# Three PSUM banks for the first image's row transposes, and the first weight product split into halves around them

A Trainium2 kernel in raw Bass, reviewed for correctness before it was run.

## The reference

~~~python
import numpy as np
import jax
import jax.numpy as jnp
def _softmax(x, axis=-1):
    return jax.nn.softmax(x, axis=axis)
def _gelu(x):
    return jax.nn.gelu(x, approximate=True)
def _silu(x):
    return jax.nn.silu(x)
def _sigmoid(x):
    return jax.nn.sigmoid(x)
def _layernorm(x, axis=-1, eps=1e-05):
    m = jnp.mean(x, axis=axis, keepdims=True)
    v = jnp.var(x, axis=axis, keepdims=True)
    return (x - m) / jnp.sqrt(v + eps)
def _scatter_add(tgt, idx, src, axis=0):
    return tgt.at[idx].add(src)
def _segment_sum(src, seg, n):
    return jax.ops.segment_sum(src, seg, n)
kernel_name = 'mk_conv_seq_d2_conv_nhwc512_r2_66afb5'
def setup_inputs(seed: int=0):
    np.random.seed(seed)
    _w = jnp.asarray
    def _rec_inputs():
        import jax
        import jax.numpy as jnp
        _gk = jax.random.key(seed)
        x = -0.0002928 + 1 * jax.random.normal(jax.random.fold_in(_gk, 1), (2, 32, 32, 256), jnp.float32)
        return x
    x = _rec_inputs()
    def _L0_conv_setup():
        import jax, jax.numpy as jnp
        import numpy as np
        GROUPS = 32
        EPS = 1e-05
        def group_norm(x, gamma, beta):
            B, H, W, C = x.shape
            xg = x.reshape(B, H, W, GROUPS, C // GROUPS)
            mean = xg.mean(axis=(1, 2, 4), keepdims=True)
            var = xg.var(axis=(1, 2, 4), keepdims=True)
            xn = ((xg - mean) * jax.lax.rsqrt(var + EPS)).reshape(B, H, W, C)
            return xn * gamma + beta
        def conv1x1(x, w, b):
            return jnp.einsum('bhwc,cd->bhwd', x, w) + b
        key = jax.random.key(seed)
        ks = jax.random.split(key, 10)
        C = 256
        s = 1.0 / np.sqrt(C)
        inp = {'x': jax.random.normal(ks[0], (2, 32, 32, C), dtype=jnp.float32), 'gamma': jnp.ones((C,), jnp.float32), 'beta': jnp.zeros((C,), jnp.float32), 'wq': jax.random.normal(ks[1], (C, C), jnp.float32) * s, 'bq': jnp.zeros((C,), jnp.float32), 'wk': jax.random.normal(ks[2], (C, C), jnp.float32) * s, 'bk': jnp.zeros((C,), jnp.float32), 'wv': jax.random.normal(ks[3], (C, C), jnp.float32) * s, 'bv': jnp.zeros((C,), jnp.float32), 'wp': jax.random.normal(ks[4], (C, C), jnp.float32) * s, 'bp': jnp.zeros((C,), jnp.float32)}
        return inp
    _L0_conv_all = _L0_conv_setup()
    _L0_conv_in = {k: v for k, v in _L0_conv_all.items() if k in ('gamma', 'beta', 'wq', 'bq', 'wk', 'bk', 'wv', 'bv', 'wp', 'bp')}
    del _L0_conv_all
    def _L1_conv_setup():
        import jax, jax.numpy as jnp
        import numpy as np
        GROUPS = 32
        EPS = 1e-06
        key = jax.random.key(seed)
        ks = jax.random.split(key, 6)
        B, H, W, C = (4, 32, 32, 256)
        s = 1.0 / np.sqrt(C)
        return {'inputs': jax.random.normal(ks[0], (B, H, W, C), dtype=jnp.float32), 'gn_gamma': jnp.ones((C,), dtype=jnp.float32), 'gn_beta': jnp.zeros((C,), dtype=jnp.float32), 'wq': jax.random.normal(ks[1], (C, C), dtype=jnp.float32) * s, 'bq': jnp.zeros((C,), dtype=jnp.float32), 'wk': jax.random.normal(ks[2], (C, C), dtype=jnp.float32) * s, 'bk': jnp.zeros((C,), dtype=jnp.float32), 'wv': jax.random.normal(ks[3], (C, C), dtype=jnp.float32) * s, 'bv': jnp.zeros((C,), dtype=jnp.float32), 'wo': jax.random.normal(ks[4], (C, C), dtype=jnp.float32) * s, 'bo': jnp.zeros((C,), dtype=jnp.float32)}
    _L1_conv_all = _L1_conv_setup()
    _L1_conv_in = {k: v for k, v in _L1_conv_all.items() if k in ('gn_gamma', 'gn_beta', 'wq', 'bq', 'wk', 'bk', 'wv', 'bv', 'wo', 'bo')}
    del _L1_conv_all
    return {'x': x, 'L0_conv_gamma': _L0_conv_in['gamma'], 'L0_conv_beta': _L0_conv_in['beta'], 'L0_conv_wq': _L0_conv_in['wq'], 'L0_conv_bq': _L0_conv_in['bq'], 'L0_conv_wk': _L0_conv_in['wk'], 'L0_conv_bk': _L0_conv_in['bk'], 'L0_conv_wv': _L0_conv_in['wv'], 'L0_conv_bv': _L0_conv_in['bv'], 'L0_conv_wp': _L0_conv_in['wp'], 'L0_conv_bp': _L0_conv_in['bp'], 'L1_conv_gn_gamma': _L1_conv_in['gn_gamma'], 'L1_conv_gn_beta': _L1_conv_in['gn_beta'], 'L1_conv_wq': _L1_conv_in['wq'], 'L1_conv_bq': _L1_conv_in['bq'], 'L1_conv_wk': _L1_conv_in['wk'], 'L1_conv_bk': _L1_conv_in['bk'], 'L1_conv_wv': _L1_conv_in['wv'], 'L1_conv_bv': _L1_conv_in['bv'], 'L1_conv_wo': _L1_conv_in['wo'], 'L1_conv_bo': _L1_conv_in['bo']}
def reference(x, L0_conv_gamma, L0_conv_beta, L0_conv_wq, L0_conv_bq, L0_conv_wk, L0_conv_bk, L0_conv_wv, L0_conv_bv, L0_conv_wp, L0_conv_bp, L1_conv_gn_gamma, L1_conv_gn_beta, L1_conv_wq, L1_conv_bq, L1_conv_wk, L1_conv_bk, L1_conv_wv, L1_conv_bv, L1_conv_wo, L1_conv_bo):
    import jax
    import jax.numpy as jnp
    def _L0_conv_ref(x, gamma, beta, wq, bq, wk, bk, wv, bv, wp, bp):
        import jax, jax.numpy as jnp
        import numpy as np
        GROUPS = 32
        EPS = 1e-05
        def group_norm(x, gamma, beta):
            B, H, W, C = x.shape
            xg = x.reshape(B, H, W, GROUPS, C // GROUPS)
            mean = xg.mean(axis=(1, 2, 4), keepdims=True)
            var = xg.var(axis=(1, 2, 4), keepdims=True)
            xn = ((xg - mean) * jax.lax.rsqrt(var + EPS)).reshape(B, H, W, C)
            return xn * gamma + beta
        def conv1x1(x, w, b):
            return jnp.einsum('bhwc,cd->bhwd', x, w) + b
        B, H, W, C = x.shape
        N = H * W
        xn = group_norm(x, gamma, beta)
        q = conv1x1(xn, wq, bq).reshape(B, N, C)
        k = conv1x1(xn, wk, bk).reshape(B, N, C)
        v = conv1x1(xn, wv, bv).reshape(B, N, C)
        scale = 1.0 / jnp.sqrt(jnp.asarray(C, x.dtype))
        scores = jnp.einsum('bnc,bmc->bnm', q, k) * scale
        attn = jax.nn.softmax(scores, axis=-1)
        out = jnp.einsum('bnm,bmc->bnc', attn, v).reshape(B, H, W, C)
        return conv1x1(out, wp, bp) + x
    def _L1_conv_ref(inputs, gn_gamma, gn_beta, wq, bq, wk, bk, wv, bv, wo, bo):
        import jax, jax.numpy as jnp
        import numpy as np
        GROUPS = 32
        EPS = 1e-06
        B, H, W, C = inputs.shape
        xg = inputs.astype(jnp.float32).reshape(B, H, W, GROUPS, C // GROUPS)
        mean = jnp.mean(xg, axis=(1, 2, 4), keepdims=True)
        var = jnp.var(xg, axis=(1, 2, 4), keepdims=True)
        xg = (xg - mean) * jax.lax.rsqrt(var + EPS)
        x = xg.reshape(B, H, W, C) * gn_gamma + gn_beta
        q = jnp.einsum('bhwc,cd->bhwd', x, wq) + bq
        k = jnp.einsum('bhwc,cd->bhwd', x, wk) + bk
        v = jnp.einsum('bhwc,cd->bhwd', x, wv) + bv
        N = H * W
        q = q.reshape(B, N, C) * (1.0 / jnp.sqrt(jnp.float32(C)))
        k = k.reshape(B, N, C)
        v = v.reshape(B, N, C)
        scores = jnp.einsum('bnc,bmc->bnm', q, k)
        attn = jax.nn.softmax(scores.astype(jnp.float32), axis=-1).astype(q.dtype)
        out = jnp.einsum('bmc,bnm->bnc', v, attn)
        out = out.reshape(B, H, W, C)
        out = jnp.einsum('bhwc,cd->bhwd', out, wo) + bo
        return out + inputs
    def _gn(v, G=32, eps=1e-05):
        B_, H_, W_, C_ = v.shape
        g = v.reshape(B_, H_, W_, G, C_ // G)
        m = jnp.mean(g, axis=(1, 2, 4), keepdims=True)
        s = jnp.var(g, axis=(1, 2, 4), keepdims=True)
        return ((g - m) / jnp.sqrt(s + eps)).reshape(v.shape)
    def _ln_c(v, eps=1e-06):
        m = jnp.mean(v, axis=-1, keepdims=True)
        s = jnp.var(v, axis=-1, keepdims=True)
        return (v - m) / jnp.sqrt(s + eps)
    def _ln_t(v, eps=1e-05):
        m = jnp.mean(v, axis=-1, keepdims=True)
        s = jnp.var(v, axis=-1, keepdims=True)
        return (v - m) / jnp.sqrt(s + eps)
    def _to_tokens(v):
        B_, H_, W_, C_ = v.shape
        return v.reshape(B_, H_ * W_, C_)
    def _from_tokens(t, like):
        return t.reshape(like.shape)
    x = _L0_conv_ref(x, L0_conv_gamma, L0_conv_beta, L0_conv_wq, L0_conv_bq, L0_conv_wk, L0_conv_bk, L0_conv_wv, L0_conv_bv, L0_conv_wp, L0_conv_bp)
    x = _L1_conv_ref(x, L1_conv_gn_gamma, L1_conv_gn_beta, L1_conv_wq, L1_conv_bq, L1_conv_wk, L1_conv_bk, L1_conv_wv, L1_conv_bv, L1_conv_wo, L1_conv_bo)
    return x
_drawn_inputs = setup_inputs
def setup_inputs(seed=0):
    import zlib
    import numpy as np
    out = dict(_drawn_inputs(seed))
    spreads = {'L0_conv_gamma': (1.0, 0.2),
     'L0_conv_beta': (0.0, 0.1),
     'L0_conv_bq': (0.0, 0.66),
     'L0_conv_bk': (0.0, 0.8),
     'L0_conv_bv': (0.0, 0.1),
     'L0_conv_bp': (0.0, 0.1),
     'L1_conv_gn_gamma': (1.0, 0.2),
     'L1_conv_gn_beta': (0.0, 0.1),
     'L1_conv_bq': (0.0, 0.8),
     'L1_conv_bk': (0.0, 0.8),
     'L1_conv_bv': (0.0, 0.1),
     'L1_conv_bo': (0.0, 0.1)}
    factors = {}
    for name, (base, spread) in spreads.items():
        noise = np.random.default_rng([zlib.crc32(name.encode()), seed]).standard_normal(out[name].shape)
        drawn = base * np.exp(spread * noise) if base else spread * noise
        out[name] = jnp.asarray(drawn.astype(out[name].dtype))
    for name, factor in factors.items():
        out[name] = (out[name] * factor).astype(out[name].dtype)
    return out
~~~

## The kernel before

This version passed the check below.

Parts that the change does not touch are left out, as marked.

~~~python
from contextlib import ExitStack
import concourse.bass as bass
from concourse import mybir
F32 = mybir.dt.float32
F32R = mybir.dt.float32r
ALU = mybir.AluOpType
ACT = mybir.ActivationFunctionType
AX_X = mybir.AxisListType.X
P = 128
GROUPS = 32
EPS = (1e-5, 1e-6)
BANK = 512
VECTORS = ("gamma", "beta", "bv", "bq", "bk", "bp")
WIDE = VECTORS[3:5]
def two_attention_layers(nc, x, layers, vectors, out):
    IMAGES, N, C = x.shape
    LAYERS = len(layers)
    UNITS = IMAGES * LAYERS
    KC = C // P
    NB = N // P
    HALVES = N // BANK
    CHUNKS = UNITS * HALVES
    QB = BANK // P
    SQ = 32
    BLOCKS = BANK // SQ
    QUARTERS = P // SQ
    BY_PE = 1
    BY_KEYS = 5
    W_COPIES = 2 * QUARTERS
    PER_GROUP = C // GROUPS
    WX = C + 2
    VX = 2 * C + 2
    SCALE = C ** -0.5
    NV = len(VECTORS)
    NR = NB // 2
    TQ = KC * HALVES
    RING = 7
    TILES = 12
    MOVED = 16 * QUARTERS * KC
    P_TILES = 16
# ... lines 41 to 44 left out
    def tile_of(c, kb):
        return (c * NB + kb) % TILES
    def exp_of(c, kb):
        return (c * NB + kb) % P_TILES
    ring_order = [("t", 0, h, k) for h in range(HALVES) for k in range(KC)]
    ring_order += [("S", 0, kb) for kb in range(NB)]
# ... lines 51 to 69 left out
    between = nc.dram_tensor("between", [IMAGES, N, C], F32, kind="Internal").ap()
    with ExitStack() as ctx:
        def sb(name, shape, dt=F32, stack=ctx):
            return stack.enter_context(nc.sbuf_tensor(name, shape, dt))
        def ps(name):
            return ctx.enter_context(nc.psum_tensor(name, [P, BANK], F32))
        def sem(name):
            return ctx.enter_context(nc.semaphore(name))
# ... lines 78 to 96 left out
        V = [sb(f"V{i}", [P, NB, VX], F32R) for i in range(2)]
        w_row = sb("w_row", [P, NB])
        R = sb("R", [P, BANK])
# ... lines 100 to 105 left out
        S = sb("S", [P, TILES, BANK])
        row_inv = sb("row_inv", [P, 2])
        bn = sb("bn", [P, KC, NR, 6])
        mv_turn = sb("mv_turn", [P, 2, SQ])
        turned = sb("turned", [P, 2, SQ])
# ... lines 111 to 120 left out
        with ExitStack() as early:
            w_raw = {(l, k): sb(f"w_{k}{l}", [P, KC, C], stack=early)
                     for l in range(LAYERS) for k in ("wq", "wk", "wv", "wp")}
            vec_rows = sb("vec_rows", [LAYERS * NV, C], stack=early)
            wide = sb("wide", [P, LAYERS, len(WIDE), C], stack=early)
            wqT = sb("wqT", [P, LAYERS, KC, C], stack=early)
            wkT_bk = sb("wkT_bk", [P, LAYERS, KC, C + 1], stack=early)
            wvT = sb("wvT", [P, LAYERS, KC, C], stack=early)
            products = sb("products", [P, LAYERS, NATT, C], stack=early)
        P_hi = sb("P_hi", [P, P_TILES, BANK], F32R)
        P_lo = sb("P_lo", [P, P_TILES, BANK], F32R)
        ring = [ps(f"ring{i}") for i in range(RING)]
        X = ps("X")
        def bank_of(*tile):
            return ring[ring_place[tile] % RING]
        ld_x = [[sem(f"ld_x{b}_{r}") for r in range(NR)] for b in range(IMAGES)]
        ld_w = {(l, k): sem(f"ld_{k}{l}") for l in range(LAYERS) for k in ("wq", "wk", "wv", "wp")}
        st_x = [[sem(f"st_x{b}_{r}") for r in range(NR)] for b in range(IMAGES)]
        mv_x = {(v, r): sem(f"mv_x{v}_{r}") for v in range(1, UNITS) for r in range(NR)}
        ld_vec = sem("ld_vec")
        ld_wide = [sem(f"ld_wide{l}") for l in range(LAYERS)]
        stored = sem("stored")
        po_const = sem("po_const")
        po_bk = sem("po_bk")
        po_resid = sem("po_resid")
        po_r0 = sem("po_r0")
        po_P = sem("po_P")
        po_w = sem("po_w")
        po_xl = sem("po_xl")
        pe_vec = sem("pe_vec")
        pe_wT = sem("pe_wT")
        pe_A = sem("pe_A")
        pe_Wx = sem("pe_Wx")
        pe_ob = sem("pe_ob")
        pe_oa = sem("pe_oa")
        pe_xT = sem("pe_xT")
        pe_t = sem("pe_t")
        pe_V = sem("pe_V")
        pe_S = sem("pe_S")
        pe_R = sem("pe_R")
        pe_M = sem("pe_M")
        pe_O = sem("pe_O")
        ac_wT = sem("ac_wT")
        ac_A = sem("ac_A")
        ac_Wx = sem("ac_Wx")
        ac_xT = sem("ac_xT")
        ac_xn = sem("ac_xn")
        ac_xh = sem("ac_xh")
        ac_t = sem("ac_t")
        ac_V = sem("ac_V")
        ac_S = sem("ac_S")
        ac_P = sem("ac_P")
        dv_ones = sem("dv_ones")
        dv_const = sem("dv_const")
        dv_vec = sem("dv_vec")
        dv_A = sem("dv_A")
        dv_Wx = sem("dv_Wx")
        dv_oc = sem("dv_oc")
        dv_ob = sem("dv_ob")
        dv_att = sem("dv_att")
        dv_turn = sem("dv_turn")
        dv_bn = sem("dv_bn")
        dv_stat = sem("dv_stat")
        dv_xn = sem("dv_xn")
        dv_xl = sem("dv_xl")
        dv_t = sem("dv_t")
        dv_V = sem("dv_V")
        dv_R = sem("dv_R")
        dv_max = sem("dv_max")
        dv_fold = sem("dv_fold")
        dv_X = sem("dv_X")
        dv_shift = sem("dv_shift")
        dv_D = sem("dv_D")
        dv_inv = sem("dv_inv")
        dv_O = sem("dv_O")
        def bias_bank(l):
            return ring[RING - 1][:, (l + 1) * KC:(l + 2) * KC]
        (AGGR, TURN, GSUM, DEV, DEV2, VARC, GVAR, BACK, VARE, R0SQ, RERR, RSTD, GAIN, GMUL, SHIFT) = range(1, 16)
        STAT = SHIFT
        def count_R(c, kb):
            return c * (NB - 1) + kb
        def wait_for_x_low(engine, v, quarters):
            if v < IMAGES:
                engine.wait_ge(dv_xl, min(v * TQ + quarters, TQ + KC))
            if v == 1 and quarters > KC:
                engine.wait_ge(po_xl, quarters - KC)
            if v >= IMAGES:
                engine.wait_ge(po_xl, KC + (v - IMAGES) * TQ + quarters)
        block = ctx.enter_context(nc.Block())
        @block.sync
        def _(sp):
            def load_image(b):
                for r in range(NR):
                    sp.dma_start(xnat[:, b, 2 * r:2 * r + 2, :], x_rows[b, :, 2 * r:2 * r + 2, :]
                                 ).then_inc(ld_x[b][r], 16)
            def load_weights(l, names):
                for name in names:
                    sp.dma_start(w_raw[l, name][:], layers[l][name].rearrange("(k p) d -> p k d", p=P)
                                 ).then_inc(ld_w[l, name], 16)
            def load_wide(l):
                at = VECTORS.index(WIDE[0])
                sp.dma_start(wide[:, l], vectors_of_layer[:, l, at:at + len(WIDE), :].to_broadcast([P, len(WIDE), C])
                             ).then_inc(ld_wide[l], 16)
            load_weights(0, ("wq", "wk"))
            load_image(0)
            load_weights(0, ("wv", "wp"))
            load_weights(1, ("wq", "wk"))
            load_wide(0)
            load_weights(1, ("wv", "wp"))
            load_wide(1)
            def load_moved(v, r, n=1):
                source = x[v] if v < IMAGES else between[v - IMAGES]
                pieces = source.rearrange("(t j) (k a c) -> k a j t c", j=SQ, k=KC, c=SQ)
                place = moved[:, :, :, :, :].rearrange("p k i g c -> p k (i g) c")
                tokens = slice(2 * QUARTERS * r, 2 * QUARTERS * (r + n))
                for k in range(KC):
                    for a in range(QUARTERS):
                        sp.dma_start(place[a * SQ:(a + 1) * SQ, k, tokens, :], pieces[k, a, :, tokens, :]
                                     ).then_inc(mv_x[v, r], 16)
            load_moved(1, 0, NR)
            load_image(1)
            for b in range(IMAGES):
                for r, n in ((0, 2), (2, 1), (3, 1)):
                    for i in range(2 * r, 2 * (r + n)):
                        sp.wait_ge(dv_O, b * NB + i + 1)
                        sp.dma_start(between[b, i * P:(i + 1) * P, :], xnat[:, b, i, :]).then_inc(st_x[b][i // 2], 16)
                    sp.wait_ge(dv_turn, b * NR + r + n)
                    for s in range(r, r + n):
                        sp.wait_ge(st_x[b][s], 32)
                    load_moved(IMAGES + b, r, n)
            for u in range(UNITS - IMAGES, UNITS):
                for i in range(NB):
                    sp.wait_ge(dv_O, u * NB + i + 1)
                    sp.dma_start(out_rows[u % IMAGES, :, i, :], xnat[:, u % IMAGES, i, :]).then_inc(stored, 16)
            sp.wait_ge(stored, 16 * IMAGES * NB)
        @block.gpsimd
        def _(pool):
            nc.gpsimd.memset(ident[:], 1.0).then_inc(po_const, 1)
            pool.wait_ge(po_const, 1)
            nc.gpsimd.affine_select(out=ident[:], in_=ident[:], compare_op=ALU.is_equal, fill=0.0, base=0,
                                    pattern=[[-1, P]], channel_multiplier=1).then_inc(po_const, 1)
            def power(v):
                pool.wait_ge(dv_stat, v * STAT + VARE)
                nc.gpsimd.tensor_tensor(r0[:], var_e[:], minus_half[:], ALU.pow).then_inc(po_r0, 1)
            def residual(u, i):
                if u == 0:
                    pool.wait_ge(pe_xT, i // 2 + 1)
                elif u < IMAGES:
                    pool.wait_ge(ld_x[u][i // 2], 16)
                else:
# ... lines 271 to 287 left out
                    nc.gpsimd.tensor_copy(by_group[to * SQ:(to + 1) * SQ, g],
                                          w_row[g * SQ:(g + 1) * SQ, :].rearrange("p (h j) -> p h j", j=QB)
                                          ).then_inc(po_w, 1)
                pool.wait_ge(po_w, (u + 1) * W_COPIES)
            def x_low(v, q):
                h, k = divmod(q, KC)
                cols = slice(h * BANK, (h + 1) * BANK)
                pool.wait_ge(ac_xh, v * TQ + q + 1)
                nc.gpsimd.tensor_tensor(xn_lo[:, k, cols], xraw[:, k, cols], xn_hi[:, k, cols].bitcast(F32),
                                        ALU.subtract).then_inc(po_xl, 1)
            pool.wait_ge(dv_const, 1)
            pool.wait_ge(dv_vec, 1)
            for l in range(LAYERS):
                nc.gpsimd.tensor_copy(wkT_bk[:, l, :, C], vec_cols[:, :, l * NV + VECTORS.index("bk")]
                                      ).then_inc(po_bk, 1)
            power(0)
            pool.wait_ge(dv_ob, 1)
            for u in range(UNITS):
                for i in range(NB):
                    residual(u, i)
                if u == 0:
                    power(1)
                values_of_queries(u)
                for kb in range(NB):
                    p_low(2 * u, kb)
                if 0 < u < UNITS - 1:
                    power(u + 1)
                    for q in range(TQ):
                        x_low(u + 1, q)
                for kb in range(NB):
                    p_low(2 * u + 1, kb)
                    if u == 0 and kb == 0:
                        for q in range(KC, TQ):
                            x_low(1, q)
        @block.scalar
        def _(act):
            act.dma_start(vec_rows[:], vectors).then_inc(ld_vec, 16)
            def raw_rows(r, bank):
                act.wait_ge(pe_xT, r + 1)
                nc.scalar.copy(xraw[:, :, 2 * r * P:2 * (r + 1) * P], bank[:, :].rearrange("p (k n) -> p k n", k=KC)
                               ).then_inc(ac_xT, 1)
            def weight_transposed(l, n):
                bank, dst = ((ring[4], wqT[:, l]), (ring[5], wkT_bk[:, l, :, 0:C]), (X, wvT[:, l]))[n]
                act.wait_ge(pe_wT, 3 * l + n + 1)
                nc.scalar.copy(dst, bank[:, :].rearrange("p (k c) -> p k c", k=KC)).then_inc(ac_wT, 1)
            def A_high(l, k):
                bank = ring[4 * l + k]
                act.wait_ge(pe_A, KC * l + k + 1)
                nc.scalar.activation(A_hi[:, l, k, :], bank[:, 0:C], ACT.Identity, scale=SCALE)
                nc.scalar.activation(Wx_hi[:, l, k, C:C + 1], bank[:, C:C + 1], ACT.Identity, scale=SCALE
                                     ).then_inc(ac_A, 1)
            def Wx_high(l, k):
                bank = ring[2 + k][:, 0:C] if l == 0 else X[:, k * C:(k + 1) * C]
                act.wait_ge(pe_Wx, KC * l + (k + 1 if l == 0 else KC))
                nc.scalar.copy(Wx_hi[:, l, k, 0:C], bank).then_inc(ac_Wx, 1)
            def normalise(v, q):
                h, k = divmod(q, KC)
                act.wait_ge(dv_stat, v * STAT + SHIFT)
                cols = slice(h * BANK, (h + 1) * BANK)
                nc.scalar.activation(xraw[:, k, cols], xraw[:, k, cols], ACT.Identity, bias=shift[:, k:k + 1],
                                     scale=gain[:, k:k + 1]).then_inc(ac_xn, 1)
            def xn_high(v, q):
                h, k = divmod(q, KC)
                if v:
                    act.wait_ge(pe_S, v * 2 * NB)
                if v:
                    act.wait_ge(ac_xn, (v - 1) * TQ + q + 1)
                else:
                    act.wait_ge(dv_xn, q + 1)
                cols = slice(h * BANK, (h + 1) * BANK)
                nc.scalar.copy(xn_hi[:, k, cols], xraw[:, k, cols]).then_inc(ac_xh, 1)
            weight_transposed(0, 0)
            weight_transposed(0, 1)
            for r in range(NR):
                raw_rows(r, ring[2 + r % 2])
                if r == 2:
                    A_high(0, 0)
            A_high(0, 1)
            weight_transposed(0, 2)
            weight_transposed(1, 0)
            weight_transposed(1, 1)
            Wx_high(0, 0)
            Wx_high(0, 1)
            weight_transposed(1, 2)
            xn_high(0, 0)
            xn_high(0, 1)
            for k in range(KC):
                A_high(1, k)
            xn_high(0, 2)
            xn_high(0, 3)
            def t_high(u, h, k):
                act.wait_ge(pe_t, u * TQ + h * KC + k + 1)
                nc.scalar.activation(t_hi[:, k, h * BANK:(h + 1) * BANK], bank_of("t", u, h, k)[:], ACT.Identity,
                                     bias=att[:, u // IMAGES, U0 + k:U0 + k + 1]).then_inc(ac_t, 1)
            def v_high(u, m):
                if u >= 2:
                    act.wait_ge(pe_O, 2 * (u - 1) * QB)
                act.wait_ge(pe_V, u * NB + m + 1)
                last = nc.scalar.copy(V[u % 2][:, m, 0:C], bank_of("V", u, m)[:, 0:C])
                if u == 0:
                    act.wait_ge(dv_att, NATT)
                    last = nc.scalar.activation(w_row[:, m:m + 1], bank_of("V", u, m)[:, C:C + 1], ACT.Identity,
                                                bias=att[:, 0, D0:D0 + 1])
                last.then_inc(ac_V, 1)
            def score_copy(c, kb):
                if c * NB + kb >= TILES:
                    act.wait_ge(po_P, c * NB + kb - TILES + 1)
                act.wait_ge(pe_S, c * NB + kb + 1)
                nc.scalar.copy(S[:, tile_of(c, kb), :], bank_of("S", c, kb)[:]).then_inc(ac_S, 1)
            def exponentials(c, kb):
                if c > 1:
                    act.wait_ge(pe_O, (c - 1) * QB)
                act.wait_ge(dv_D, c * NB + kb + 1)
                tile = tile_of(c, kb)
                nc.scalar.activation(P_hi[:, exp_of(c, kb), :], S[:, tile, :], ACT.Exp)
                nc.scalar.activation(S[:, tile, :], S[:, tile, :], ACT.Exp).then_inc(ac_P, 1)
            for h in range(HALVES):
                for k in range(KC):
                    t_high(0, h, k)
            for k in range(KC):
                Wx_high(1, k)
            for kb in range(NB):
                score_copy(0, kb)
            for m in range(NB):
                v_high(0, m)
            for kb in range(NB):
                score_copy(1, kb)
                if kb:
                    exponentials(0, kb - 1)
            exponentials(0, NB - 1)
            for q in range(TQ):
                normalise(1, q)
                if q:
                    xn_high(1, q - 1)
                if q == 2:
                    exponentials(1, 0)
            xn_high(1, TQ - 1)
            for kb in range(1, 5):
                if kb == 4:
                    t_high(1, 0, 0)
                exponentials(1, kb)
            t_high(1, 0, 1)
            for u in range(1, UNITS):
                before, first, second = 2 * u - 1, 2 * u, 2 * u + 1
                more = u < UNITS - 1
                for m in range(0 if u == 1 else 4, NB):
                    v_high(u, m)
                    if u == 1 and m in (1, 4, 7):
                        exponentials(before, 5 + m // 3)
                    if u > 1 and m == 5:
                        exponentials(before, 7)
                for kb in range(NB):
# ... lines 440 to 464 left out
        def _(dve):
# ... lines 466 to 476 left out
            def statistics_of(v, r):
                if v == 0:
                    dve.wait_ge(ac_xT, r + 1)
                else:
                    if v > 1:
                        wait_for_x_low(dve, v - 1, TQ)
                    dve.wait_ge(mv_x[v, 0 if v == 1 or r == 1 else r], MOVED)
                    nc.vector.transpose(xraw[:, :, 2 * r * P:2 * (r + 1) * P],
                                        moved[:, :, 2 * r:2 * r + 2].rearrange("p k i g c -> p k (i g c)")
                                        ).then_inc(dv_turn, 1)
                    dve.wait_ge(dv_turn, (v - 1) * NR + r + 1)
                for k in range(KC):
                    last = nc.vector.bn_stats(bn[:, k, r, :], xraw[:, k, 2 * r * P:2 * (r + 1) * P])
                last.then_inc(dv_bn, 1)
            def A_low(l, k):
                bank = ring[4 * l + k]
                dve.wait_ge(ac_A, KC * l + k + 1)
                nc.vector.scalar_tensor_tensor(A_lo[:, l, k, :], bank[:, 0:C], SCALE,
# ... lines 495 to 498 left out
            def Wx_low(l, k):
                bank = ring[2 + k][:, 0:C] if l == 0 else X[:, k * C:(k + 1) * C]
                dve.wait_ge(ac_Wx, KC * l + (k + 1 if l == 0 else KC))
                nc.vector.tensor_tensor(Wx_lo[:, l, k, 0:C], bank, Wx_hi[:, l, k, 0:C].bitcast(F32), ALU.subtract
# ... lines 503 to 514 left out
            def output_biases():
                dve.wait_ge(pe_oa, 1)
                nc.vector.tensor_copy(out_bias[:, :, :], ring[RING - 1][:, :].rearrange("p (l c) -> p l c", l=LAYERS)
                                      ).then_inc(dv_ob, 1)
            def channel_statistics(v):
                dve.wait_ge(dv_bn, v * NR + NR)
                for k in range(KC):
                    last = nc.vector.bn_aggr(mv_turn[:, :, k],
# ... lines 523 to 579 left out
            nc.vector.tensor_copy(vec_cols[:], X[:, 0:KC * LAYERS * NV].rearrange("p (k r) -> p k r", k=KC)
                                  ).then_inc(dv_vec, 1)
            for r in range(NR):
                statistics_of(0, r)
            channel_statistics(0)
# ... lines 585 to 689 left out
            for kb in range(1, NB):
                running_max(0, kb)
                if kb < NR:
                    statistics_of(1, kb)
                if kb == NR:
                    channel_statistics(1)
            for m in range(QB):
# ... lines 697 to 738 left out
                        shifted(before, 6 + m // 4)
                for kb in range(1, NB):
                    running_max(first, kb)
                    if more and kb in (4, 7):
                        statistics_of(u + 1, kb // 3 - 1)
                maxima_to_all(first)
                output(before, 0)
                for kb in range(4):
                    shifted(first, kb)
                output(before, 1)
                t_low(u, 1, 0)
                shifted(first, 4)
                t_low(u, 1, 1)
                shifted(first, 5)
                shifted(first, 6)
                shifted(first, 7)
                output(before, 2)
                output(before, 3)
                def statistics_again():
                    if more:
                        affine_map(u + 1)
                for kb in range(1, 5):
                    running_max(second, kb)
                if more:
                    statistics_of(u + 1, 2)
                running_max(second, 5)
                running_max(second, 6)
                if more:
                    statistics_of(u + 1, 3)
                    channel_statistics(u + 1)
                    turn_statistics(u + 1)
                running_max(second, 7)
                if more:
                    turned_deviation(u + 1)
                    turned_variance(u + 1)
                maxima_to_all(second, statistics_again)
                output(first, 0)
                shifted(second, 0)
                shifted(second, 1)
                if not more:
                    shifted(second, 2)
                    shifted(second, 3)
                output(first, 1)
                if more:
                    shifted(second, 2)
                    shifted(second, 3)
                    output(first, 2)
                    shifted(second, 4)
                    output(first, 3)
                    t_low(u + 1, 0, 0)
                    shifted(second, 5)
                    t_low(u + 1, 0, 1)
                    shifted(second, 6)
                else:
                    for kb in range(4, NB):
                        shifted(second, kb)
                    output(first, 2)
                    output(first, 3)
            for j in range(QB):
                output(CHUNKS - 1, j)
        @block.tensor
        def _(pe):
            def transpose_weight(l, n):
                name, bank = (("wq", ring[4]), ("wk", ring[5]), ("wv", X))[n]
                pe.wait_ge(ld_w[l, name], 16)
                if l:
                    pe.wait_ge(ac_wT, n + 1)
                elif name == "wv":
                    pe.wait_ge(dv_vec, 1)
                for kd in range(KC):
                    for kc in range(KC):
                        last = nc.tensor.transpose(bank[:, kd * C + kc * P:kd * C + (kc + 1) * P],
                                                   w_raw[l, name][:, kc, kd * P:(kd + 1) * P], ident[:])
                last.then_inc(pe_wT, 1)
            def A_product(l, mc):
                bank = ring[4 * l + mc]
                pe.wait_ge(ac_wT, 3 * l + 2)
                pe.wait_ge(po_bk, l + 1)
                for kd in range(KC):
                    last = nc.tensor.matmul(bank[:, 0:C + 1], wqT[:, l, kd, mc * P:(mc + 1) * P],
                                            wkT_bk[:, l, kd, :], start=(kd == 0), stop=(kd == KC - 1))
                last.then_inc(pe_A, 1)
            def Wx_product(l, mc):
                pe.wait_ge(ac_wT, 3 * l + 3)
                pe.wait_ge(ld_w[l, "wp"], 16)
                bank = ring[2 + mc][:, 0:C] if l == 0 else X[:, mc * C:(mc + 1) * C]
                for kd in range(KC):
                    last = nc.tensor.matmul(bank, wvT[:, l, kd, mc * P:(mc + 1) * P],
                                            w_raw[l, "wp"][:, kd, :], start=(kd == 0), stop=(kd == KC - 1))
                last.then_inc(pe_Wx, 1)
            def output_bias(l):
                pe.wait_ge(ld_w[l, "wp"], 16)
                r = l * NV + VECTORS.index("bv")
                for k in range(KC):
                    for kd in range(KC):
                        last = nc.tensor.matmul(bias_bank(l)[:, k:k + 1], w_raw[l, "wp"][:, kd, k * P:(k + 1) * P],
                                                vec_cols[:, kd, r:r + 1], start=(kd == 0), stop=(kd == KC - 1))
                last.then_inc(pe_ob, 1)
            def output_biases_to_all():
                pe.wait_ge(dv_oc, LAYERS)
                for l in range(LAYERS):
                    for k in range(KC):
                        last = nc.tensor.transpose(ring[RING - 1][:, l * C + k * P:l * C + (k + 1) * P],
                                                   bias_col[:, l, k:k + 1].to_broadcast([P, P]), ident[:])
                last.then_inc(pe_oa, 1)
            def transpose_rows(bank, r):
                for k in range(KC):
                    for i in range(2):
                        last = nc.tensor.transpose(bank[:, (2 * k + i) * P:(2 * k + i + 1) * P],
                                                   xnat[:, 0, 2 * r + i, k * P:(k + 1) * P], ident[:])
                last.then_inc(pe_xT, 1)
            def wait_for_bank(*tile):
                n = ring_place[tile] - RING
                if n < 0:
                    if tile[0] == "S":
                        pe.wait_ge(dv_A, LAYERS * KC)
                    if ring_place[tile] == RING - 1:
                        pe.wait_ge(dv_ob, 1)
                    return
                kind, *at = ring_order[n]
                if kind == "t":
                    pe.wait_ge(dv_t, at[0] * TQ + at[1] * KC + at[2] + 1)
                elif kind == "V":
                    pe.wait_ge(dv_V, at[0] * NB + at[1] + 1)
                elif kind == "O":
                    pe.wait_ge(dv_O, at[0] * QB + at[1] + 1)
                elif at[1] == 0:
                    pe.wait_ge(ac_S, at[0] * NB + 1)
                else:
                    pe.wait_ge(dv_R, count_R(*at))
            def keep_running(n):
                for _ in range(n):
                    nc.tensor.matmul(ring[RING - 1][:, 0:P], R[:, 0:P], R[:, 0:P], start=True, stop=True)
            pe.wait_ge(dv_ones, 1)
            keep_running(6)
            pe.wait_ge(po_const, 2)
            transpose_weight(0, 0)
            pe.wait_ge(ld_vec, 16)
            for k in range(KC):
                last = nc.tensor.transpose(X[:, k * LAYERS * NV:(k + 1) * LAYERS * NV],
                                           vec_rows[:, k * P:(k + 1) * P], ident[0:LAYERS * NV, 0:LAYERS * NV])
            last.then_inc(pe_vec, 1)
            transpose_weight(0, 1)
            for r in range(NR):
                pe.wait_ge(ld_x[0][r], 16)
                if r >= 2:
                    pe.wait_ge(ac_xT, r - 1)
                transpose_rows(ring[2 + r % 2], r)
                if r == 0:
                    A_product(0, 0)
            A_product(0, 1)
            transpose_weight(0, 2)
            output_bias(0)
            transpose_weight(1, 0)
            transpose_weight(1, 1)
            for mc in range(KC):
                Wx_product(0, mc)
            transpose_weight(1, 2)
            output_bias(1)
            for mc in range(KC):
                A_product(1, mc)
            Wx_product(1, 0)
            def t_product(u, h, k):
                l = u // IMAGES
                if u == 0:
                    if h == 0:
                        pe.wait_ge(dv_A, KC)
                    else:
                        pe.wait_ge(dv_Wx, KC)
                wait_for_bank("t", u, h, k)
                bank = bank_of("t", u, h, k)
                cols = slice(h * BANK, (h + 1) * BANK)
                mine = slice(k * P, (k + 1) * P)
                for kc in range(KC):
                    if k == 0:
                        wait_for_x_low(pe, u, h * KC + kc + 1)
                    nc.tensor.matmul(bank[:], A_lo[:, l, kc, mine], xn_hi[:, kc, cols], start=(kc == 0), stop=False)
                    nc.tensor.matmul(bank[:], A_hi[:, l, kc, mine], xn_lo[:, kc, cols], start=False, stop=False)
                    last = nc.tensor.matmul(bank[:], A_hi[:, l, kc, mine], xn_hi[:, kc, cols],
                                            start=False, stop=(kc == KC - 1))
                last.then_inc(pe_t, 1)
            def values(u, m):
                l = u // IMAGES
                wait_for_bank("V", u, m)
                wait_for_x_low(pe, u, (m // QB + 1) * KC)
                bank = bank_of("V", u, m)[:, 0:WX]
                rows = slice(m * P, (m + 1) * P)
                for kc in range(KC):
                    nc.tensor.matmul(bank, xn_lo[:, kc, rows], Wx_hi[:, l, kc, :], start=(kc == 0), stop=False)
                    nc.tensor.matmul(bank, xn_hi[:, kc, rows], Wx_lo[:, l, kc, :], start=False, stop=False)
                    last = nc.tensor.matmul(bank, xn_hi[:, kc, rows], Wx_hi[:, l, kc, :],
                                            start=False, stop=(kc == KC - 1))
                last.then_inc(pe_V, 1)
            def scores(c, kb):
                u, h = divmod(c, 2)
                pe.wait_ge(dv_t, u * TQ + (h + 1) * KC)
                wait_for_bank("S", c, kb)
                bank = bank_of("S", c, kb)
                keys = slice(kb * P, (kb + 1) * P)
                cols = slice(h * BANK, (h + 1) * BANK)
                for kc in range(KC):
                    nc.tensor.matmul(bank[:], xn_lo[:, kc, keys], t_hi[:, kc, cols], start=(kc == 0), stop=False)
                    nc.tensor.matmul(bank[:], xn_hi[:, kc, keys], t_lo[:, kc, cols], start=False, stop=False)
                    last = nc.tensor.matmul(bank[:], xn_hi[:, kc, keys], t_hi[:, kc, cols],
                                            start=False, stop=(kc == KC - 1))
                last.then_inc(pe_S, 1)
            def maxima_by_query(c):
                pe.wait_ge(dv_R, count_R(c, NB - 1))
                if c:
                    pe.wait_ge(dv_D, c * NB)
                else:
                    pe.wait_ge(dv_Wx, LAYERS * KC)
                for j in range(QB):
                    last = nc.tensor.transpose(X[:, j * P:(j + 1) * P], R[:, j * P:(j + 1) * P], ident[:])
                last.then_inc(pe_R, 1)
            def shift_to_all(c):
                pe.wait_ge(dv_shift, 2 * c + 2)
                for j in range(QB):
                    last = nc.tensor.transpose(X[:, j * P:(j + 1) * P], neg_shift[:, j:j + 1].to_broadcast([P, P]),
                                               ident[:])
                last.then_inc(pe_M, 1)
            def attend(c, j, kb):
                v, tile, mine = V[(c // 2) % 2], exp_of(c, kb), slice(j * P, (j + 1) * P)
                bank = bank_of("O", c, j)
                nc.tensor.matmul(bank[:, 0:C + 2], P_hi[:, tile, mine], v[:, kb, 0:C + 2], start=(kb == 0), stop=False)
                nc.tensor.matmul(bank[:, 0:C], P_hi[:, tile, mine], v[:, kb, C + 2:VX], start=False, stop=False)
                last = nc.tensor.matmul(bank[:, 0:C + 2], P_lo[:, tile, mine], v[:, kb, 0:C + 2],
                                        start=False, stop=(kb == NB - 1))
                if kb == NB - 1:
# ... lines 968 to 1031 left out
def kernel(**inputs):
# ... lines 1033 to 1038 left out
    def dram(name, a):
        a = _np.ascontiguousarray(a)
        arrays[f"in_{name}"] = a
        return nc.dram_tensor(f"in_{name}", a.shape, _mybir.dt.from_np(a.dtype), kind="ExternalInput").ap()
# ... lines 1043 to 1045 left out
    out = nc.dram_tensor("out_0", inputs["x"].shape, _mybir.dt.float32, kind="ExternalOutput").ap()
    two_attention_layers(nc, x.rearrange("b h w c -> b (h w) c"), layers, vectors,
                         out.rearrange("b h w c -> b (h w) c"))
    r = _run(nc, [arrays], core_ids=[0])
    return r.results[0]["out_0"]
~~~

## The change

The start of the kernel turns the rows of image 0 on the TensorEngine while the ScalarEngine copies them out to `xraw`. The change spreads the four row groups over three banks through `rows_bank`, borrowing the last ring bank, so that only the last group waits for an earlier copy. The first query-key product is issued in halves by `A_half`, one half between the last two row groups and the other after them. The ScalarEngine copies all raw rows before it takes up the two `A_high` results.

~~~diff
--- before.py
+++ after.py
@@ -192,8 +192,10 @@
         dv_shift = sem("dv_shift")
         dv_D = sem("dv_D")
         dv_inv = sem("dv_inv")
         dv_O = sem("dv_O")
+        def rows_bank(r):
+            return ring[(2, 3, RING - 1, 2)[r]]
         def bias_bank(l):
             return ring[RING - 1][:, (l + 1) * KC:(l + 2) * KC]
         (AGGR, TURN, GSUM, DEV, DEV2, VARC, GVAR, BACK, VARE, R0SQ, RERR, RSTD, GAIN, GMUL, SHIFT) = range(1, 16)
         STAT = SHIFT
@@ -358,12 +360,11 @@
                 nc.scalar.copy(xn_hi[:, k, cols], xraw[:, k, cols]).then_inc(ac_xh, 1)
             weight_transposed(0, 0)
             weight_transposed(0, 1)
             for r in range(NR):
-                raw_rows(r, ring[2 + r % 2])
-                if r == 2:
-                    A_high(0, 0)
-            A_high(0, 1)
+                raw_rows(r, rows_bank(r))
+            for k in range(KC):
+                A_high(0, k)
             weight_transposed(0, 2)
             weight_transposed(1, 0)
             weight_transposed(1, 1)
             Wx_high(0, 0)
@@ -809,16 +810,19 @@
                     for kc in range(KC):
                         last = nc.tensor.transpose(bank[:, kd * C + kc * P:kd * C + (kc + 1) * P],
                                                    w_raw[l, name][:, kc, kd * P:(kd + 1) * P], ident[:])
                 last.then_inc(pe_wT, 1)
-            def A_product(l, mc):
+            def A_half(l, mc, kd):
                 bank = ring[4 * l + mc]
                 pe.wait_ge(ac_wT, 3 * l + 2)
                 pe.wait_ge(po_bk, l + 1)
+                last = nc.tensor.matmul(bank[:, 0:C + 1], wqT[:, l, kd, mc * P:(mc + 1) * P],
+                                        wkT_bk[:, l, kd, :], start=(kd == 0), stop=(kd == KC - 1))
+                if kd == KC - 1:
+                    last.then_inc(pe_A, 1)
+            def A_product(l, mc):
                 for kd in range(KC):
-                    last = nc.tensor.matmul(bank[:, 0:C + 1], wqT[:, l, kd, mc * P:(mc + 1) * P],
-                                            wkT_bk[:, l, kd, :], start=(kd == 0), stop=(kd == KC - 1))
-                last.then_inc(pe_A, 1)
+                    A_half(l, mc, kd)
             def Wx_product(l, mc):
                 pe.wait_ge(ac_wT, 3 * l + 3)
                 pe.wait_ge(ld_w[l, "wp"], 16)
                 bank = ring[2 + mc][:, 0:C] if l == 0 else X[:, mc * C:(mc + 1) * C]
@@ -880,13 +884,14 @@
             last.then_inc(pe_vec, 1)
             transpose_weight(0, 1)
             for r in range(NR):
                 pe.wait_ge(ld_x[0][r], 16)
-                if r >= 2:
-                    pe.wait_ge(ac_xT, r - 1)
-                transpose_rows(ring[2 + r % 2], r)
-                if r == 0:
-                    A_product(0, 0)
+                if r == NR - 1:
+                    pe.wait_ge(ac_xT, 1)
+                transpose_rows(rows_bank(r), r)
+                if r == 2:
+                    A_half(0, 0, 0)
+            A_half(0, 0, 1)
             A_product(0, 1)
             transpose_weight(0, 2)
             output_bias(0)
             transpose_weight(1, 0)
~~~

## The check

The check is the build for the chip, then a run in the instruction-level simulator with its race detector on. The run must end, and the outputs must be finite and agree with the reference within bounds. The ways it can end:

A. it passes
B. a data race: two accesses to the same memory (SBUF, PSUM or DRAM) that nothing orders, a PSUM bank conflict among them
C. a semaphore race: a wait that different increments can meet, or an increment or clear that is not ordered with a wait and can change what the wait sees
D. deadlock or hang: instructions wait on each other for ever, whether the build finds the cycle, the simulator stops, or the run times out
E. NaN or inf turns up in an output or on the way
F. wrong values: finite, but they differ from the reference by more than the check allows
G. a read of memory that was never written or still holds another tile's data, or an access out of bounds
H. the build refuses the kernel: no space, an operand or instruction that the hardware rules do not allow, or a check of the builder such as low-precision accumulation
I. the chip stops the program with an error

## The review, before the run

**Bank map after the change.** `ring[(2, 3, RING - 1, 2)[r]]` with `RING = 7` sends row groups 0 to 3 to ring[2], ring[3], ring[6] and ring[2].

**ring[2], group 3 over group 0.** The PE waits `ac_xT >= 1` when `r == NR - 1`. The first `ac_xT` increment comes from `raw_rows(0)`, the reader of ring[2]. Safe.

**ring[2] and ring[3] into `Wx_product(0, mc)`.** It waits `ac_wT >= 3`. The third `ac_wT` increment is `weight_transposed(0, 2)`, which ACT issues after all four `raw_rows`. Safe.

**ring[6], before the transposes.** Only `keep_running(6)` wrote it, on the PE itself, and nothing read it. Safe.

**ring[6], after the transposes.** This bank deserves the least trust. `raw_rows(2)` on ACT reads all 512 columns of ring[6] and raises `ac_xT` to 3. The next PE writer of the bank is `output_bias(0)`. Its target is `bias_bank(0)` = `ring[RING - 1][:, 2:4]`, inside the range ACT reads.

The waits the PE performs between the group-2 transposes and that write are:
- `A_half(0, 0, 0)`: `ac_wT >= 2` and `po_bk >= 1`. Both `ac_wT` increments precede every `raw_rows` on ACT.
- Group 3: `ld_x[0][3]` and `ac_xT >= 1`, which covers `raw_rows(0)` only.
- `A_half(0, 0, 1)` and `A_product(0, 1)`: the same `ac_wT` and `po_bk` values.
- `transpose_weight(0, 2)`: `ld_w[0, "wv"]` and `dv_vec >= 1`. For l = 0 it has no `ac_wT` wait.
- `output_bias(0)`: `ld_w[l, "wp"]` only.

None of these needs `ac_xT >= 3`. The SP weight loads have no compute wait before them.

`dv_vec` cannot carry the order through the omitted DVE lines. In the old code the PE waited for `po_bk`, hence for `dv_vec`, inside the r = 0 trip. A `dv_vec` that depended on the third row copy would have deadlocked there, and those lines are unchanged.

So ACT's read of ring[6] and the PE's write to columns 2:4 are unordered. In time the PE has several fp32 products and eight transposes to run first, so the values may come out right. A detector that goes by semaphores still sees a write after a read with no edge. The Trainium skill's PSUM page also says a PE write against a ScalarE access in one bank and quadrant is a collision that semaphores must prevent. The old code was clean because ring[6] had no reader before `output_bias(0)`. A wait of `ac_xT >= 3` there would close it.

**Later users of ring[6].** `output_bias(1)` follows `Wx_product(0, ...)`, whose `ac_wT >= 3` covers `raw_rows(2)`. `output_biases_to_all` waits `dv_oc`, and the first score tile in the bank waits `dv_ob`. Safe.

**Split accumulation.** `A_half(0, 0, 0)` opens ring[0] with start. Group 3's transposes go to ring[2], so they clear no written-bits of ring[0]. `A_half(0, 0, 1)` then accumulates. Safe.

**Counts.** `pe_A` rises only at `kd == KC - 1`, once per (l, mc), four in all as before. `pe_xT` and `ac_xT` still total four each.

**Deadlock.** ACT now needs all four `pe_xT` values before `A_high(0, 0)`. From ACT, the PE needs only `ac_xT >= 1` and earlier ACT work to supply them. No cycle.

**WAR on ring[0] and ring[1].** The first `t` tiles wait `dv_A >= KC`, which follows `ac_A`. Safe.

**Layouts and numerics.** The transposes, their copies and both halves' operands keep their shapes. No new tensor or dtype appears.

Chances: A 9%, B 85%, C 1%, D 1%, E 0.5%, F 2%, G 0.5%, H 0.5%, I 0.5%.

Forecast: B

## The result

The version failed with a data race.

~~~text
PsumBankConflict: PSUM bank conflict (core 0): PE WRITE(ring6) and the earlier Activation READ(ring6) both use PSUM bank 6, partitions 0-31, and nothing orders them: the earlier instruction is Activation instruction #6 and engine PE is only synchronized with Activation instructions through #4. Two engines may not access one 2048-byte PSUM bank within the same 32-partition quadrant at the same time, reads included and whether or not their bytes overlap (here partitions 0-127 on Activation and 0-127 on PE): the bank is one single-ported RAM per partition and the hardware does not arbitrate. On trn2 the NEFF runs to completion and NRT reports TRAINIUM_NC_ERROR_TYPE_PSUM_COLLISION (NRT_EXEC_COMPLETED_WITH_ERR, code 1004), a colliding read can return corrupted data and a colliding Activation or DVE write is mostly dropped; measured for every pairing of a PE write, an Activation read or write and a DVE read or write in one block, clean across quadrants and across banks. Order the two with a semaphore wait, or put them on different banks. (neuron-cc's scheduler fences such pairs, in a pass concourse does not run; Tile serializes the accesses to each PSUM bank.)
Prior Instruction I-522 : ACT TensorCopy wait:S[pe_xT]>=3 out=[dt.float32@xraw_set+512:[[2048, 128], [1024, 2], [1, 256]]] in=[dt.float32@ring6_set:[[512, 128], [1, 512]]]  update:S[ac_xT]++1
Current Instruction I-2233 :  PE Matmult wait:S[ld_wp0]>=16 out=[dt.float32@ring6_set+2:[[512, 128], [1, 1]]] in=[dt.float32@vec_cols_set+2:[[24, 128], [1, 1]], dt.float32@w_wp0_set:[[512, 128], [1, 128]]] start_tensor_calc=True stop_tensor_calc=False tile_size=(128, 128) tile_position=(0, 0) 
~~~

## The repair

A later version passed the same check. Against the failing version:

~~~diff
--- before.py
+++ after.py
@@ -826,18 +826,20 @@
                 pe.wait_ge(ac_wT, 3 * l + 3)
                 pe.wait_ge(ld_w[l, "wp"], 16)
                 bank = ring[2 + mc][:, 0:C] if l == 0 else X[:, mc * C:(mc + 1) * C]
                 for kd in range(KC):
                     last = nc.tensor.matmul(bank, wvT[:, l, kd, mc * P:(mc + 1) * P],
                                             w_raw[l, "wp"][:, kd, :], start=(kd == 0), stop=(kd == KC - 1))
                 last.then_inc(pe_Wx, 1)
             def output_bias(l):
                 pe.wait_ge(ld_w[l, "wp"], 16)
+                if l == 0:
+                    pe.wait_ge(ac_xT, 3)
                 r = l * NV + VECTORS.index("bv")
                 for k in range(KC):
                     for kd in range(KC):
                         last = nc.tensor.matmul(bias_bank(l)[:, k:k + 1], w_raw[l, "wp"][:, kd, k * P:(k + 1) * P],
                                                 vec_cols[:, kd, r:r + 1], start=(kd == 0), stop=(kd == KC - 1))
                 last.then_inc(pe_ob, 1)
             def output_biases_to_all():
                 pe.wait_ge(dv_oc, LAYERS)
                 for l in range(LAYERS):
~~~

## Why

**The bank that changed hands.** The change sends row group 2 to a new bank: `ring[(2, 3, RING - 1, 2)[r]]` gives ring[6] for r = 2, since `RING = 7`. On the ScalarEngine, `raw_rows(2)` copies that whole bank into `xraw` and raises `ac_xT` to 3. Before the change, groups 0 to 3 used only ring[2] and ring[3].

ring[6] already had another use. `bias_bank(l)` is `ring[RING - 1][:, (l + 1) * KC:(l + 2) * KC]`, so with KC = 2 `output_bias(0)` writes columns 2 and 3 of ring[6]. Its only wait is `pe.wait_ge(ld_w[l, "wp"], 16)`, which concerns a weight load. With the PE's earlier waits, that was enough while no other engine read ring[6] beforehand.

**Matching the message.**
- The earlier instruction waits `S[pe_xT]>=3`, reads all 512 columns of ring6 and writes `xraw_set+512`. With r = 2 the destination starts at 2·2·128 = 512, so it is `raw_rows(2)`.
- The later instruction waits `S[ld_wp0]>=16`, writes one column at `ring6_set+2` and reads `vec_cols_set+2` and `w_wp0_set`. `VECTORS.index("bv")` is 2, so this is `output_bias(0)` at k = 0; `start_tensor_calc=True` with `stop_tensor_calc=False` makes it kd = 0.
- The PE "is only synchronized with Activation instructions through #4", and the reader is #6. Each `raw_rows` issues one copy and the first three are consecutive, so #4 is `raw_rows(0)`. That is what `pe.wait_ge(ac_xT, 1)` before the last row group supplies.

**Why nothing else orders them.** After the group-2 transposes the PE waits on `ac_wT >= 2`, `po_bk >= 1`, a load of x, `ac_xT >= 1`, the load of `wv`, `dv_vec >= 1` and the load of `wp`. Both `ac_wT` increments come before every `raw_rows` on the ScalarEngine. The "#4" in the message settles that no left-out line carries a later edge.

The write and the read share the bank and all its partitions, and the written column is among those being read. It is both a bank conflict and a write after a read that nothing orders before it.

**The repair.** The whole repair is `if l == 0:` with `pe.wait_ge(ac_xT, 3)` in `output_bias`. `ac_xT` is raised by the row copies alone, in order, on completion, so a value of 3 means the copy out of ring[6] has ended. This is a cure: the wait names the reader that was missing.

It adds no cycle. In code order the PE issues the group-2 transposes first, and they supply the `pe_xT` that `raw_rows(2)` waits for. The wait comes later.

The condition `l == 0` suffices. `output_bias(1)` comes after it in the PE's order, and after `Wx_product(0, mc)`, which waits `ac_wT >= 3`, an increment issued after all four row copies.

**What has no part in it.** Splitting the first product into `A_half`, moving the `A_high` calls behind the row copies, and the reuse of ring[2] by group 3 are all unchanged in the version that passed.

**What is open.** The run shows that no order existed, not that the two accesses overlapped in time or that any value came out wrong.

## On a chip

It could do harm: the Trainium skill's PSUM page says a TensorEngine write and a ScalarEngine read in one bank and quadrant at once raise an error at the end of the run (status 1004), and that colliding reads mostly return wrong data, here in the part of `xraw` that `raw_rows(2)` fills. Whether the two would meet in time is not shown: the PE has eight transposes, four matmuls and several waits between the group-2 transposes and the write.

## The review in hindsight

The forecast and the place were both right. The deciding step was to list every wait the PE performs between the group-2 transposes and `output_bias(0)` and to ask of each which ScalarEngine instruction it proves finished: "None of these needs `ac_xT >= 3`."

The step on `dv_vec` closed a gap that left-out DVE lines could have opened. It used the old code's wait on `po_bk` inside the r = 0 trip to show that `dv_vec` could not depend on the third row copy. The message's "through #4" agrees. The wait the review proposed is the one the repair adds.

## What to carry to other kernels

When a scratch value is moved to a PSUM bank that looks idle, list every earlier and later access to that bank, narrow slices under another name such as `bias_bank` included, and find what orders each with the new write and the new read. A wait that was complete for the old use may name only its inputs. Count the semaphore value each wait proves: `ac_xT >= 1` covers the first copy, not the third. Order by whole bank and quadrant, since two engines' accesses there at the same time conflict, reads included, whether or not the bytes overlap.
